# A change to a kernel

A Trainium2 kernel in raw Bass. Each change is traced through the code before it is run; then its result is given, and at the end why.

## The inputs

The reference program's inputs, by name, type and shape:

~~~text
x: float32 [2, 512, 32, 32]
L0_conv_bn1_g: float32 [512]
L0_conv_bn1_b: float32 [512]
L0_conv_bn2_g: float32 [512]
L0_conv_bn2_b: float32 [512]
L0_conv_qw: float32 [8, 64, 64]
L0_conv_kw: float32 [8, 64, 64]
L0_conv_vw: float32 [8, 64, 64]
L0_conv_out_w: float32 [512, 512]
L0_conv_out_b: float32 [512]
L0_conv_off_dw_w: float32 [64, 1, 6, 6]
L0_conv_off_dw_b: float32 [64]
L0_conv_off_pw_w: float32 [2, 64]
L0_conv_cpb_w1: float32 [2, 128]
L0_conv_cpb_b1: float32 [128]
L0_conv_cpb_w2: float32 [128, 128]
L0_conv_cpb_b2: float32 [128]
L0_conv_cpb_w3: float32 [128, 1]
L0_conv_cpb_b3: float32 [1]
L0_conv_mlp_w1: float32 [2048, 512]
L0_conv_mlp_b1: float32 [2048]
L0_conv_mlp_w2: float32 [512, 2048]
L0_conv_mlp_b2: float32 [512]
L1_conv_gn_w: float32 [512]
L1_conv_gn_b: float32 [512]
L1_conv_qkv_w: float32 [1536, 512]
L1_conv_qkv_b: float32 [1536]
L1_conv_proj_w: float32 [512, 512]
L1_conv_proj_b: float32 [512]
~~~

## The kernel

This version passes the check below. Parts that the changes do not touch are left out, as marked.

~~~python
import math
from contextlib import ExitStack
import numpy as np
import concourse.bass as bass
from concourse import mybir
B, C, HH, WW = 2, 512, 32, 32
T = HH * WW
P = 128
CC = C // P
G, DH = 8, 64
NCH = B * CC
HD = WD = 8
J = HD * WD
HALF = T // 2
HID = 4 * C
HC = HID // P
EPS = 1e-5
STEPS = J // 2
NG = 32
GCH = C // NG
_COLS = {}
def _col(name, width):
    at = sum(w for _, w in _COLS.values())
    _COLS[name] = (at, width)
for _n, _w in (("bn1_g", CC), ("bn1_b", CC), ("bn2_g", CC), ("bn2_b", CC), ("out_b", CC), ("mlp_b2", CC),
               ("gn_w", CC), ("gn_b", CC), ("proj_b", CC), ("mlp_b1", HC), ("q_b", CC), ("k_b", CC),
# ... lines 27 to 30 left out
SMALL = sum(w for _, w in _COLS.values())
_CONST = {}
# ... lines 33 to 35 left out
NCONST = sum(w for _, w in _CONST.values())
def deformable_then_attention(nc, x_d, small_d, const_d, onehot_d, qw_d, kw_d, vw_d, ow_d, w1_d, w2_d, qkw_d, vpw_d,
# ... lines 38 to 40 left out
    ACT = mybir.ActivationFunctionType
    ALU = mybir.AluOpType
    AX = mybir.AxisListType
    X = AX.X
    outer = ExitStack()
    with outer:
        def sb(ctx, name, shape, dt=fp32):
            return ctx.enter_context(nc.sbuf_tensor(name, shape, dt))
        def pb(ctx, name, shape):
            return ctx.enter_context(nc.psum_tensor(name, shape, fp32))
        def sem(ctx, name):
            return ctx.enter_context(nc.semaphore(name))
# ... lines 53 to 56 left out
        def sm(name, a=0, b=None):
            at, w = _COLS[name]
            return small[:, at + a:at + (w if b is None else b)]
        def co(name, a=0, b=None):
            at, w = _CONST[name]
            return const[:, at + a:at + (w if b is None else b)]
        ident = co("ident")
        ow = sb(outer, "ow", [P, CC, C])
# ... lines 65 to 67 left out
        with ExitStack() as l0:
# ... lines 69 to 72 left out
            with ExitStack() as a:
# ... lines 74 to 113 left out
                def _(sp):
                    sp.dma_start(small[:, :], small_d).then_inc(s_small, 16)
                    for cc in range(CC):
                        sp.dma_start(xs[:, cc, :, :], x_d[:, cc, :, :]).then_inc(s_x[cc], 16)
                        if cc == 0:
                            sp.dma_start(qw[:, :, :], qw_d).then_inc(s_qw, 16)
                            sp.dma_start(const[:, :], const_d).then_inc(s_w, 16)
                    sp.dma_start(kw[:, :, :], kw_d).then_inc(s_w, 16)
                    sp.dma_start(vw[:, :, :], vw_d).then_inc(s_w, 16)
                    sp.dma_start(ow[:, :, :], ow_d).then_inc(ow_in, 16)
                @block.tensor
                def _(pe):
                    pe.wait_ge(s_qw, 16)
                    pe.wait_ge(s_w, 48)
                    for i in range(NCH * 2):
                        n, h = i // 2, i % 2
                        b, cc = n % B, n // B
                        pe.wait_ge(s_xn, cc + 1)
                        if i >= 4:
                            pe.wait_ge(s_qc, i - 3)
                        nc.tensor.matmul(pq[:, i % 4, :], qw[:, cc, :], xn[:, cc, b, h * HALF:(h + 1) * HALF],
                                         start=True, stop=True).then_inc(s_q, 1)
                    for i in range(B * 8):
                        b, t = i // 8, i % 8
                        if i >= 4:
                            pe.wait_ge(s_tc, i - 3)
                        for cc in range(CC):
                            mm = nc.tensor.transpose(pt[:, i % 4, cc * P:(cc + 1) * P],
                                                     xn[:, cc, b, t * P:(t + 1) * P], ident)
                        mm.then_inc(s_t, 1)
                    pe.wait_ge(s_gelu, 1)
                    pe.wait_ge(s_qc, 2 * NCH)
                    dwf = dw[:, :, :, :].rearrange("p a b c -> p (a b c)")
                    pe.wait_ge(s_tc, B * 8)
                    for v, name in enumerate(("pw_feat", "pw_x", "pw_y")):
                        for par in range(2):
                            r = slice(par * DH, (par + 1) * DH)
                            o = pq[:, 2 * v + par, :] if v < 2 else pt[:, par, :]
                            at = _COLS[name][0]
                            nc.tensor.matmul(o, small[r, at:at + P], dwf[r, :], start=True, stop=True).then_inc(s_off, 1)
                    wtf = wt.rearrange("p t (a n j) -> p t a n j", a=2, n=NCH)
                    pe.wait_ge(s_wt, 8)
                    for n in range(NCH):
                        b, cc = n // CC, n % CC
                        for par in range(2):
                            r = slice(par * DH, (par + 1) * DH)
                            for t in range(8):
                                mm = nc.tensor.matmul(pt[r, 2, n * J:(n + 1) * J],
                                                      xnt[:, b, t, cc * P + par * DH:cc * P + (par + 1) * DH],
                                                      wtf[:, t, par, n, :], start=(t == 0), stop=(t == 7))
                    mm.then_inc(s_kv, 1)
                    pe.wait_ge(s_kvc, 2)
                    for n in range(NCH):
                        mm = nc.tensor.matmul(pt[:, 3, n * J:(n + 1) * J], kw[:, n % CC, :], kv[:, n, 0, :],
                                              start=True, stop=True)
                    mm.then_inc(s_k, 1)
                    pe.wait_ge(s_tanh, 6)
                    for n in range(NCH):
                        mm = nc.tensor.matmul(pq[:, n // 4, (n % 4) * P:(n % 4 + 1) * P],
                                              kv[:, n, :, :].rearrange("p a j -> p (a j)"), vw[:, n % CC, :],
                                              start=True, stop=True)
                    mm.then_inc(s_k, 1)
                @block.scalar
                def _(act):
                    for i in range(NCH * 2):
                        n, h = i // 2, i % 2
                        b, cc = n % B, n // B
                        act.wait_ge(s_q, i + 1)
                        nc.scalar.activation(q[:, b * CC + cc, h * HALF:(h + 1) * HALF], pq[:, i % 4, :],
                                             ACT.Copy).then_inc(s_qc, 1)
                    for i in range(B * 8):
                        act.wait_ge(s_t, i + 1)
                        nc.scalar.activation(xnt[:, i // 8, i % 8, :], pt[:, i % 4, :], ACT.Copy).then_inc(s_tc, 1)
                    dwf = dw[:, :, :, :].rearrange("p a b c -> p (a b c)")
                    act.wait_ge(s_dw, 1)
                    nc.scalar.activation(dwf, dwf, ACT.Gelu, bias=sm("dw_b")).then_inc(s_gelu, 1)
                    for v, dst in enumerate((th_f, th_x, th_y)):
                        for par in range(2):
                            act.wait_ge(s_off, 2 * v + par + 1)
                            o = pq[:, 2 * v + par, :] if v < 2 else pt[:, par, :]
                            nc.scalar.activation(dst[:, par * 512:(par + 1) * 512], o, ACT.Tanh).then_inc(s_tanh, 1)
                    act.wait_ge(s_f, 1)
                    nc.scalar.activation(s1, th_f, ACT.Abs).then_inc(s_fa, 1)
                    act.wait_ge(s_fa, 1)
                    nc.scalar.activation(s1, s1, ACT.Ln, bias=1.0).then_inc(s_fa, 1)
                    nc.scalar.activation(s2, th_f, ACT.Sign).then_inc(s_fa, 1)
                    act.wait_ge(s_f, 3)
                    act.wait_ge(s_fa, 3)
                    nc.scalar.activation(hx, th_x, ACT.Abs, bias=co("neg_ix")).then_inc(s_hy, 1)
                    for t in range(8):
                        if t == 0:
                            act.wait_ge(s_f, 4)
                            act.wait_ge(s_hy, 1)
                        if t >= 2:
                            act.wait_ge(s_hv, t)
                        nc.scalar.activation((th_x, s1)[t % 2], th_y, ACT.Abs, bias=co("neg_iy", t, t + 1)).then_inc(s_hy, 1)
                    act.wait_ge(s_kv, 1)
                    nc.scalar.activation(kv[:, :, 0, :], pt[:, 2, :].rearrange("p (n j) -> p n j", n=NCH),
                                         ACT.Copy).then_inc(s_kvc, 1)
                    act.wait_ge(s_k, 2)
                    for h in range(2):
                        nc.scalar.activation(vall[:, h * 4:(h + 1) * 4, :].rearrange("p a b -> p (a b)"), pq[:, h, :],
                                             ACT.Copy).then_inc(s_kc, 1)
                @block.vector
                def _(dve):
# ... lines 219 to 295 left out
            with ExitStack() as bctx:
# ... lines 297 to 349 left out
                LAST_M = STEPS - 1
                UN = 2 * STEPS
# ... lines 352 to 367 left out
                def _(sp):
                    sp.nop()
                @block.tensor
                def _(pe):
# ... lines 372 to 376 left out
                    def third(slot, pair_last):
                        for ih in range(2):
                            for jb in range(2):
                                at = ih * J + jb * 32
                                mm = nc.tensor.matmul(sim[at:at + 32, :], wz[:, slot, :], h2[:, slot, jb, ih, :],
                                                      start=False, stop=pair_last, skip_group_check=True)
                        mm.then_inc(l3_done, 1)
# ... lines 384 to 392 left out
                    def turn(r):
                        if not (isinstance(r, int) and r < 2):
                            pe.wait_ge(ao_done, 2 * r - 2)
                        for i in range(4):
                            mm = nc.tensor.transpose(miscf[:, i * P:(i + 1) * P], sims[:, i * P:(i + 1) * P], ident)
                        mm.then_inc(turned, 1)
# ... lines 399 to 467 left out
                def _(act):
                    def hi(u, jb):
                        nc.scalar.activation(h1h[:, u, :], p1[:, jb, :], ACT.Relu).then_inc(hi_done, 1)
# ... lines 471 to 476 left out
                    def exp(r):
                        act.wait_ge(shifted, r)
                        nc.scalar.activation(prob[:, :, :], prob[:, :, :], ACT.Exp).then_inc(exp_done, 1)
                    def copy_pt(r):
                        act.wait_ge(turned_back, r)
                        if not (isinstance(r, int) and r < 2):
                            act.wait_ge(pv_done, 2 * r - 2)
                        nc.scalar.activation(pts[:, :], miscf, ACT.Copy).then_inc(pt_copied, 1)
                    def copy_out(r, n, pp, ih):
                        act.wait_ge(pv_done, 2 * r - 1 + ih)
                        rr = slice(pp * DH, (pp + 1) * DH)
                        o = (ao[rr, n, ih * HALF:(ih + 1) * HALF] if isinstance(n, int) else
                             ao[rr, bass.ds(n, 1), ih * HALF:(ih + 1) * HALF].rearrange("p a t -> p (a t)"))
                        nc.scalar.activation(o, miscf[rr, :], ACT.Copy).then_inc(ao_done, 1)
                    def step(n, par, m, prev, nxt, parity=None):
                        sp_ = m % 2 if parity is None else parity
# ... lines 493 to 531 left out
                def _(dve):
                    def lo(u, jb):
                        nc.vector.scalar_tensor_tensor(out=h1l[:, u, :], in0=p1[:, jb, :], scalar=0.0,
                                                       in1=h1h[:, u, :].bitcast(fp32), op0=ALU.max,
                                                       op1=ALU.subtract).then_inc(lo_done, 1)
                    def window(m, slot):
                        at = _COLS["w3_window"][0] + 31
                        src = (small[:, at - m:at - m + 32] if isinstance(m, int) else
                               small[:, bass.ds(at - m, 32)])
                        nc.vector.tensor_copy(wz[:, slot, :], src).then_inc(wz_ready, 1)
                    def shift(r):
# ... lines 543 to 594 left out
                def _(pool):
                    pool.dma_start(onehot[:, :], onehot_d).then_inc(const_ready, 16)
                    nc.gpsimd.memset(vh[0:64, :, :].bitcast(fp32), 0.0).then_inc(rows_own, 1)
                    w1r = sm("w1_rows")[:, None, :].to_broadcast([P, 2, P])
                    b1r = sm("b1_rows")[:, None, :].to_broadcast([P, 2, P])
                    featf = feat[:, :, :, :].rearrange("p a n j -> p (a n j)")
                    def make_rows(n, par, m, slot):
                        s = (2 * n + par) * STEPS + m
                        own = 3 * s + 1
                        at = par * (NCH * J) + n * J + m
                        f = (featf[:, at:at + 33:32] if isinstance(at, int) else featf[:, bass.ds(at, 2, 32)])
                        if isinstance(s, int) and s == 0:
                            pool.wait_ge(rows_own, 1)
                        else:
                            pool.wait_ge(rows_ready, s)
                            pool.sem_inc(pool_held, 1)
                        nc.gpsimd.tensor_tensor(v1[:, :, :], w1r, f[:, :, None].to_broadcast([P, 2, P]), ALU.mult
                                                ).then_inc(rows_own, 1)
                        pool.wait_ge(rows_own, own + 1)
                        nc.gpsimd.tensor_tensor(v2[:, :, :], v1[:, :, :], b1r, ALU.add).then_inc(rows_own, 1)
                        pool.wait_ge(rows_own, own + 2)
                        nc.gpsimd.tensor_tensor(vh[64:P, :, :], v1[64:P, :, :],
                                                sm("b1_rows")[64:P, None, :].to_broadcast([64, 2, P]), ALU.add
                                                ).then_inc(rows_own, 1)
                        pool.wait_ge(rows_own, own + 3)
                        if not (isinstance(s, int) and s < 2):
                            pool.wait_ge(l1_done, 2 * s - 2)
                        nc.gpsimd.tensor_tensor(tsl[:, slot, :, :], v2[:, :, :], vh[:, :, :].bitcast(fp32),
                                                ALU.subtract).then_inc(rows_ready, 1)
                    def copy_queries(n, r, prev):
                        if prev:
                            pool.wait_ge(seed_done, r)
                            pool.sem_inc(pool_held, 1)
                        dyn = not isinstance(n, int)
                        qsrc = q[:, bass.ds(n, 1), :].rearrange("p a t -> p (a t)") if dyn else q[:, n, :]
                        ksrc = kall[:, bass.ds(n, 1), :].rearrange("p a t -> p (a t)") if dyn else kall[:, n, :]
                        nc.gpsimd.tensor_copy(qs[:, :], qsrc).then_inc(kq_ready, 1)
                        nc.gpsimd.tensor_copy(ks[:, :], ksrc).then_inc(kq_ready, 1)
                    def copy_values(r, pn, pp):
                        if not (isinstance(r, int) and r < 2):
                            pool.wait_ge(pv_done, 2 * r - 2)
                            pool.sem_inc(pool_held, 1)
                        vsrc = (vall[:, pn, pp * DH:(pp + 1) * DH] if isinstance(pn, int) else
                                vall[:, bass.ds(pn, 1), pp * DH:(pp + 1) * DH].rearrange("p a t -> p (a t)"))
                        nc.gpsimd.tensor_copy(vs[:, :], vsrc).then_inc(vs_ready, 1)
                    def step(n, par, m, prev, nxt, parity=None):
                        sp_ = m % 2 if parity is None else parity
                        r = 2 * n + par
                        make_rows(n, par, m, sp_)
                        if isinstance(m, int) and m == 0 and par == 0:
                            copy_queries(n, r, prev)
                        if isinstance(m, int) and m == 3 and prev:
                            copy_values(r, n if par == 1 else n - 1, 1 - par)
                    walk(pool, step)
                    copy_values(2 * NCH, NCH - 1, 1)
# ... lines 650 to 653 left out
        with ExitStack() as c:
            HPP = 2
            PARTS = HC // HPP
            NB = 2 * B
            PW = HPP * P
# ... lines 659 to 686 left out
            def _(sp):
                for e in range(PARTS):
                    if e > 0:
                        sp.wait_ge(split_lo, 2 * e)
                    sp.dma_start(raw1[:, :, :], w1_d[:, :, e * PW:(e + 1) * PW]).then_inc(raw_in, 16)
                    sp.dma_start(raw2[:, :, :], w2_d[:, e * HPP:(e + 1) * HPP, :]).then_inc(raw_in, 16)
                    if e == 1:
                        sp.wait_ge(sum_ready, D0)
                        sp.dma_start(qkw, qkw_d).then_inc(aw_in, 16)
                        sp.dma_start(vpw, vpw_d).then_inc(aw_in, 16)
                        sp.dma_start(pw[:, :, :], pw_d).then_inc(aw_in, 16)
            @block.gpsimd
            def _(pool):
                def split(e, par):
                    if not isinstance(e, int) or e >= 2:
                        pool.wait_ge(sum_ready, CC * NB * (e - 1) + D0)
                    pool.wait_ge(raw_in, 32 * e + 32)
                    pool.sem_inc(pool_held, 1)
                    nc.gpsimd.tensor_copy(up_h[:, par, :, :], raw1[:, :, :]).then_inc(split_hi, 1)
                    nc.gpsimd.tensor_copy(down_h[:, par, :, :], raw2[:, :, :]).then_inc(split_hi, 1)
                    for i, (lo, raw, hi) in enumerate(((up_l, raw1, up_h), (down_l, raw2, down_h))):
                        pool.wait_ge(split_hi, 2 * e + i + 1)
                        pool.sem_inc(pool_held, 1)
                        nc.gpsimd.tensor_tensor(lo[:, par, :, :], raw[:, :, :], hi[:, par, :, :].bitcast(fp32),
                                                ALU.subtract).then_inc(split_lo, 1)
                split(0, 0)
                split(1, 1)
                with pool.Fori(1, PARTS // 2) as r:
                    split(2 * r, 0)
                    split(2 * r + 1, 1)
            @block.tensor
            def _(pe):
                def hidden(e, par, k, s):
                    if k == 0:
                        pe.wait_ge(split_lo, 2 * e + 2)
                    for i in range(HPP):
                        pe.wait_ge(h_free, HPP * s + i + 1)
                        pe.sem_inc(pe_held, 1)
                        for n, (w, x) in enumerate(((up_h, xbh), (up_h, xbl), (up_l, xbh))):
                            for ci in range(CC):
                                mm = nc.tensor.matmul(pa[:, (HPP * k + i) % 4, :], w[:, par, ci, i * P:(i + 1) * P],
                                                      x[:, ci, k, :], start=(n == 0 and ci == 0),
                                                      stop=(n == 2 and ci == CC - 1))
                        mm.then_inc(h_ready, 1)
                def back(e, par, k, s):
                    pe.wait_ge(hdl_ready, HPP * s + HPP)
                    for oc in range(CC):
                        pe.wait_ge(summed, D0 + CC * s + oc - 3)
                        pe.sem_inc(pe_held, 1)
                        for n, (w, x) in enumerate(((down_h, hdh), (down_l, hdh), (down_h, hdl))):
                            for i in range(HPP):
                                mm = nc.tensor.matmul(pd[:, oc, :], w[:, par, i, oc * P:(oc + 1) * P],
                                                      x[:, k % 2, i, :], start=(n == 0 and i == 0),
                                                      stop=(n == 2 and i == HPP - 1))
                        mm.then_inc(sum_ready, 1)
                pe.wait_ge(ow_in, 16)
                for k in range(NB):
                    for oc in range(CC):
                        d = CC * k + oc
                        if d >= 4:
                            pe.wait_ge(summed, d - 3)
                        for ci in range(CC):
                            mm = nc.tensor.matmul(pd[:, oc, :], ow[:, ci, oc * P:(oc + 1) * P],
                                                  ao[:, k // 2 * CC + ci, (k % 2) * HALF:(k % 2 + 1) * HALF],
                                                  start=(ci == 0), stop=(ci == CC - 1))
                        mm.then_inc(sum_ready, 1)
                pe.wait_ge(xb_ready, CC)
                hidden(0, 0, 0, 0)
                pe.wait_ge(xb_ready, CC * NB)
                def two_parts(r, last):
                    for j in range(2 * NB):
                        s = 2 * NB * r + j
                        if not (last and j == 2 * NB - 1):
                            j1 = j + 1
                            hidden(2 * r + j1 // NB, j1 // NB % 2, j1 % NB, s + 1)
                        back(2 * r + j // NB, j // NB, j % NB, s)
                with pe.Fori(0, PARTS // 2 - 1) as r:
                    two_parts(r, False)
                two_parts(PARTS // 2 - 1, True)
            @block.scalar
            def _(act):
                act.sem_inc(h_free, 4)
                act.wait_ge(bn2_ready, 1)
                for k in range(NB):
                    for oc in range(CC):
                        act.wait_ge(summed, CC * k + oc + 1)
                        nc.scalar.activation(xbh[:, oc, k, :], xs[:, oc, k // 2, (k % 2) * HALF:(k % 2 + 1) * HALF],
                                             ACT.Identity, bias=sm("bn2_b", oc, oc + 1), scale=bn2_s[:, oc:oc + 1]
                                             ).then_inc(xbh_ready, 1)
                def part(e):
                    for k in range(NB):
                        s = NB * e + k
                        at = _COLS["mlp_b1"][0]
                        for i in range(HPP):
                            if not (isinstance(e, int) and s == 0):
                                act.wait_ge(hdl_ready, HPP * s + i - 1)
                            act.wait_ge(h_ready, HPP * s + i + 1)
                            act.sem_inc(act_held, 1)
                            bias = (small[:, at + HPP * e + i:at + HPP * e + i + 1] if isinstance(e, int) else
                                    small[:, bass.ds(HPP * e + (at + i), 1)])
                            nc.scalar.activation(gl[:, i, :], pa[:, (HPP * k + i) % 4, :], ACT.Gelu, bias=bias
                                                 ).then_inc(h_free, 1)
                            act.wait_ge(sum_ready, D0 + CC * s - CC)
                            act.wait_ge(h_free, 4 + HPP * s + i + 1)
                            act.sem_inc(act_held, 1)
                            nc.scalar.activation(hdh[:, k % 2, i, :], gl[:, i, :], ACT.Copy).then_inc(hdh_ready, 1)
                act.wait_ge(xb_ready, CC * NB)
                part(0)
                with act.Fori(1, PARTS) as e:
                    part(e)
            @block.vector
            def _(dve):
                def xk(oc, k):
                    return xs[:, oc, k // 2, (k % 2) * HALF:(k % 2 + 1) * HALF]
                nc.vector.tensor_scalar(bn2_s[:, :], sm("bn2_g"), 1.0 / math.sqrt(1.0 + EPS), None, ALU.mult
                                        ).then_inc(bn2_ready, 1)
                dve.wait_ge(bn2_ready, 1)
                for k in range(NB):
                    for oc in range(CC):
                        d = CC * k + oc
                        dve.wait_ge(sum_ready, d + 1)
                        nc.vector.scalar_tensor_tensor(out=xk(oc, k), in0=pd[:, oc, :], scalar=sm("out_b", oc, oc + 1),
                                                       in1=xk(oc, k), op0=ALU.add, op1=ALU.add).then_inc(summed, 1)
                        dve.wait_ge(summed, d + 1)
                        if d >= 2:
                            dve.wait_ge(xb_ready, d - 1)
                        nc.vector.tensor_scalar(xt[:, oc % 2, :], xk(oc, k), bn2_s[:, oc:oc + 1], sm("bn2_b", oc, oc + 1),
                                                ALU.mult, ALU.add).then_inc(xt_ready, 1)
                        dve.wait_ge(xt_ready, d + 1)
                        dve.wait_ge(xbh_ready, d + 1)
                        nc.vector.tensor_tensor(xbl[:, oc, k, :], xt[:, oc % 2, :], xbh[:, oc, k, :].bitcast(fp32),
                                                ALU.subtract).then_inc(xb_ready, 1)
                def hidden_rest(s, k):
                    for i in range(HPP):
                        dve.wait_ge(sum_ready, D0 + CC * s - CC)
                        dve.wait_ge(hdh_ready, HPP * s + i + 1)
                        dve.sem_inc(dve_held, 1)
                        nc.vector.tensor_tensor(hdl[:, k % 2, i, :], gl[:, i, :], hdh[:, k % 2, i, :].bitcast(fp32),
                                                ALU.subtract).then_inc(hdl_ready, 1)
                def add(s, k, last=False):
                    for oc in range(CC):
                        dve.wait_ge(sum_ready, D0 + CC * s + oc + 1)
                        dve.wait_ge(summed, D0 + CC * s + oc - (CC * NB - 1))
                        dve.sem_inc(dve_held, 1)
                        if last:
                            nc.vector.scalar_tensor_tensor(out=xk(oc, k), in0=pd[:, oc, :],
                                                           scalar=sm("mlp_b2", oc, oc + 1), in1=xk(oc, k),
                                                           op0=ALU.add, op1=ALU.add).then_inc(summed, 1)
                        else:
                            nc.vector.tensor_tensor(xk(oc, k), pd[:, oc, :], xk(oc, k), ALU.add).then_inc(summed, 1)
                    if last:
                        dve.wait_ge(summed, D0 + CC * s + CC)
                        for oc in range(CC):
                            ins = nc.vector.bn_stats(stats[:, k // 2, k % 2, oc, :], xk(oc, k))
                        ins.then_inc(stats_done, 1)
                def part(e, last):
                    for k in range(NB):
                        s = NB * e + k
                        hidden_rest(s, k)
                        if not (isinstance(e, int) and s == 0):
                            add(s - 1, (k - 1) % NB, last and k > 0)
                part(0, False)
                with dve.Fori(1, PARTS - 1) as e:
                    part(e, False)
                part(PARTS - 1, True)
                add(NB * PARTS - 1, NB - 1, True)
        with ExitStack() as d:
            att = sb(d, "att", [P, CC, T])
            xg = sb(d, "xg", [P, CC, T])
            qhl = sb(d, "qhl", [P, 2, 2, T], f32r)
            khh = sb(d, "khh", [P, 2, 2, T], f32r)
            kll = sb(d, "kll", [P, 2, 2, T], f32r)
            qlo = sb(d, "qlo", [P, T], f32r)
            va = sb(d, "va", [P, 8, C])
            pr = sb(d, "pr", [P, 4, T])
            ptr = (ao[:, CC + 2:CC + 4, :].rearrange("p a (b c) -> p a b c", c=P), sb(d, "ptr", [P, 2, 8, P]))
            mv = sb(d, "mv", [P, 2, CC * B])
            dev = sb(d, "dev", [P, CC * B])
            gsc = sb(d, "gsc", [P, CC, B])
            gbi = sb(d, "gbi", [P, CC, B])
            mvt = sb(d, "mvt", [P, CC * B, 2])
            rmax = sb(d, "rmax", [P, 4])
            rmx8 = sb(d, "rmx8", [P, 4])
            rsum = sb(d, "rsum", [P, 4])
            rinv = sb(d, "rinv", [P, 4])
            ps = pb(d, "ps", [P, 2, T])
            pp_ = pb(d, "pp_", [P, 2, HALF])
            po = pb(d, "po", [P, HALF])
            pq2 = pb(d, "pq2", [P, HALF])
            banks = [ps[:, i // 2, (i % 2) * HALF:(i % 2 + 1) * HALF] for i in range(4)]
            def made_in(c, t):
                return pq2[:, :] if c % CC or t in (0, 3) else pp_[:, t - 1, :]
            st_own = sem(d, "st_own")
            st_v = sem(d, "st_v")
            gm = sem(d, "gm")
            gd = sem(d, "gd")
            sq = sem(d, "sq")
            gready = sem(d, "gready")
            xg_ready = sem(d, "xg_ready")
            pj = sem(d, "pj")
            pj_used = sem(d, "pj_used")
            made = sem(d, "made")
            rounded = sem(d, "rounded")
            rest = sem(d, "rest")
            dup = sem(d, "dup")
            qk_done = sem(d, "qk_done")
            mx = sem(d, "mx")
            mx8 = sem(d, "mx8")
            ex = sem(d, "ex")
            ri = sem(d, "ri")
            nm = sem(d, "nm")
            tr = sem(d, "tr")
            tra = sem(d, "tra")
            trb = sem(d, "trb")
            pv = sem(d, "pv")
            pvc = sem(d, "pvc")
            fin = sem(d, "fin")
            stored = sem(d, "stored")
            block = d.enter_context(nc.Block())
            HP = CC
            TT = T // P
            UN2 = HP * TT * 2
            MAKE_AT = {2: 0, 4: 1, 6: 2, 8: 3}
            VT = 8
            @block.sync
            def _(sp):
                for b in range(B):
                    for hp in range(HP):
                        c = b * HP + hp
                        sp.wait_ge(rounded, 4 * (c + 1))
                        sp.wait_ge(rest, 4 * (c + 1))
                        for hh in range(2):
                            mine, other = slice(hh * DH, (hh + 1) * DH), slice((1 - hh) * DH, (2 - hh) * DH)
                            sp.dma_start(qhl[other, c % 2, hh, :].bitcast(fp32), qlo[mine, :].bitcast(fp32)).then_inc(dup, 16)
                            sp.dma_start(khh[other, c % 2, hh, :].bitcast(fp32), khh[mine, c % 2, hh, :].bitcast(fp32)).then_inc(dup, 16)
                            sp.dma_start(kll[other, c % 2, hh, :].bitcast(fp32), kll[mine, c % 2, hh, :].bitcast(fp32)).then_inc(dup, 16)
                    for i in range(8):
                        sp.wait_ge(fin, 8 * b + i + 1)
                        oc, th = i // 2, i % 2
                        sp.dma_start(out_d[:, oc, b, th * HALF:(th + 1) * HALF],
                                     xs[:, oc, b, th * HALF:(th + 1) * HALF]).then_inc(stored, 16)
                sp.wait_ge(stored, 16 * 8 * B)
            @block.tensor
            def _(pe):
                pe.wait_ge(gm, 1)
                nc.tensor.matmul(po[:, 0:CC * B], co("group_mean"), mv[:, 0, :], start=True, stop=True
                                 ).then_inc(gd, 1)
                pe.wait_ge(gm, 2)
                nc.tensor.matmul(pq2[:, 0:CC * B], co("group_mean"), dev[:, :], start=True, stop=True
                                 ).then_inc(gd, 1)
                pe.wait_ge(aw_in, 48)
                def project(b, i, lhs, rhs):
                    n = 2 * VT * b + i
                    if n >= 4:
                        pe.wait_ge(pj_used, n - 3)
                    for ci in range(CC):
                        mm = nc.tensor.matmul(banks[i % 4], lhs(ci), rhs(ci), start=(ci == 0), stop=(ci == CC - 1))
                    mm.then_inc(pj, 1)
                def make(c, t):
                    n = 4 * c + t
                    if c % HP == 0:
                        pe.wait_ge(*((gready, 1) if n == 0 else (rest, 4 * c if t < 3 else n - 2)))
                    else:
                        pe.wait_ge(rest, n)
                    at = (t // 2) * C + (c % HP) * P
                    for ci in range(CC):
                        mm = nc.tensor.matmul(made_in(c, t), qkw[:, ci, at:at + P], xg[:, ci, (t % 2) * HALF:(t % 2 + 1) * HALF],
                                              start=(ci == 0), stop=(ci == CC - 1))
                    mm.then_inc(made, 1)
                def scores(b, v):
                    u, c, tt, hh = b * UN2 + v, b * HP + v // 16, v // 2 % TT, v % 2
                    if v % 16 == 0:
                        pe.wait_ge(dup, 96 * (c + 1))
                    if v >= 2:
                        pe.wait_ge(ex, u - 1)
                    else:
                        pe.wait_ge(pj_used, 2 * VT * b + VT)
                    for sh in range(2):
                        cols = slice(sh * HALF, (sh + 1) * HALF)
                        nc.tensor.matmul(ps[:, hh, cols], qhl[:, c % 2, hh, tt * P:(tt + 1) * P], khh[:, c % 2, hh, cols],
                                         start=True, stop=False)
                        mm = nc.tensor.matmul(ps[:, hh, cols], qhl[:, c % 2, hh, tt * P:(tt + 1) * P],
                                              kll[:, c % 2, hh, cols], start=False, stop=True)
                    mm.then_inc(qk_done, 1)
                def turn(b, v):
                    u = b * UN2 + v
                    pe.wait_ge(nm, u + 1)
                    if u > 0:
                        pe.wait_ge(tra, u)
                        pe.wait_ge(trb, u)
                    for st in range(8):
                        mm = nc.tensor.transpose(pp_[:, st // 4, (st % 4) * P:(st % 4 + 1) * P],
                                                 pr[:, u % 4, st * P:(st + 1) * P], ident)
                        if st % 4 == 3:
                            mm.then_inc(tr, 1)
                def weighted(b, g, part):
                    hp, n = g // TT, b * (UN2 // 2) + g
                    if part == 0:
                        pe.wait_ge(tra, 2 * n + 2)
                        pe.wait_ge(trb, 2 * n + 2)
                        if n % 4 == 0 and n > 0:
                            pe.wait_ge(pvc, n // 4)
                    for st in range(4 * part, 4 * part + 4):
                        for hh in range(2):
                            at = (2 * hp + hh) * DH
                            mm = nc.tensor.matmul(po[hh * DH:(hh + 1) * DH, (n % 4) * P:(n % 4 + 1) * P],
                                                  va[:, st, at:at + DH], ptr[n % 2][:, hh, st, :],
                                                  start=(st == 0), stop=(st == 7), skip_group_check=True)
                    if part == 1:
                        mm.then_inc(pv, 1)
                for b in range(B):
                    pe.wait_ge(xg_ready, CC * (b + 1))
                    for t in range(4):
                        make(b * HP, t)
                    for i in range(VT):
                        project(b, i, lambda ci: xg[:, ci, i * P:(i + 1) * P], lambda ci: vpw[:, ci, :])
                    for v in range(UN2):
                        scores(b, v)
                        if v >= 6:
                            weighted(b, v // 2 - 3, v % 2)
                        if v >= 2:
                            turn(b, v - 2)
                        if v % 16 in MAKE_AT and v // 16 < HP - 1:
                            make(b * HP + v // 16 + 1, MAKE_AT[v % 16])
                    weighted(b, UN2 // 2 - 3, 0)
                    turn(b, UN2 - 2)
                    weighted(b, UN2 // 2 - 3, 1)
                    turn(b, UN2 - 1)
                    for g in (UN2 // 2 - 2, UN2 // 2 - 1):
                        weighted(b, g, 0)
                        weighted(b, g, 1)
                    pe.wait_ge(pvc, (UN2 // 8) * (b + 1))
                    for i in range(8):
                        oc, th = i // 2, i % 2
                        project(b, VT + i, lambda ci: pw[:, ci, oc * P:(oc + 1) * P],
                                lambda ci: att[:, ci, th * HALF:(th + 1) * HALF])
            @block.scalar
            def _(act):
                act.wait_ge(sq, 1)
                nc.scalar.activation(gsc[:, :, :], gsc[:, :, :], ACT.Sqrt).then_inc(sq, 1)
                def round_(c, t):
                    n = 4 * c + t
                    act.wait_ge(made, n + 1)
                    dst, bias = (qhl, "q_b") if t < 2 else (khh, "k_b")
                    for hh in range(2):
                        mine = slice(hh * DH, (hh + 1) * DH)
                        at = _COLS[bias][0] + c % HP
                        ins = nc.scalar.activation(dst[mine, c % 2, hh, (t % 2) * HALF:(t % 2 + 1) * HALF],
                                                   made_in(c, t)[mine, :],
                                                   ACT.Identity, bias=small[mine, at:at + 1])
                    ins.then_inc(rounded, 1)
                def half_copy(b, v):
                    u = b * UN2 + v
                    act.wait_ge(tr, 2 * u + 1)
                    if u >= 4:
                        act.wait_ge(pv, (u - 4) // 2 + 1)
                    nc.scalar.activation(ptr[u // 2 % 2][:, u % 2, 0:4, :], pp_[:, 0, :].rearrange("p (a b) -> p a b", a=4),
                                         ACT.Copy).then_inc(tra, 1)
                def out_copy(b, g):
                    n = b * (UN2 // 2) + g
                    act.wait_ge(pv, n + 1)
                    nc.scalar.activation(att[:, g // TT, (g // 4 % 2) * HALF:(g // 4 % 2 + 1) * HALF], po[:, :],
                                         ACT.Copy).then_inc(pvc, 1)
                for b in range(B):
                    act.wait_ge(gready, 1)
                    for cc in range(CC):
                        if b > 0:
                            act.wait_ge(pj_used, 2 * VT * b)
                        nc.scalar.activation(xg[:, cc, :], xs[:, cc, b, :], ACT.Identity, bias=gbi[:, cc, b:b + 1],
                                             scale=gsc[:, cc, b:b + 1]).then_inc(xg_ready, 1)
                    for t in range(4):
                        round_(b * HP, t)
                    for v in range(UN2):
                        u = b * UN2 + v
                        if v >= 2:
                            half_copy(b, v - 2)
                        act.wait_ge(mx8, u + 1)
                        if u >= 4:
                            act.wait_ge(tr, 2 * u - 6)
                        nc.scalar.activation(pr[:, u % 4, :], ps[:, u % 2, :], ACT.Exp, bias=rmx8[:, u % 4:u % 4 + 1],
                                             scale=DH ** -0.5, accum_out=rsum[:, u % 4:u % 4 + 1]).then_inc(ex, 1)
                        if v % 16 - 1 in MAKE_AT and v // 16 < HP - 1:
                            round_(b * HP + v // 16 + 1, MAKE_AT[v % 16 - 1])
                        if v >= 6 and v % 2 == 1 and (v // 2 - 3) % 4 == 3:
                            out_copy(b, v // 2 - 3)
                    half_copy(b, UN2 - 2)
                    half_copy(b, UN2 - 1)
                    out_copy(b, UN2 // 2 - 1)
            @block.vector
            def _(dve):
                own = 0
                def chain(ins):
                    nonlocal own
                    own += 1
                    ins.then_inc(st_v, 1)
                    dve.wait_ge(st_v, own)
                for i in range(CC * B):
                    last = nc.vector.bn_aggr(mvt[:, i, :], stats[:, i % B, :, i // B, :])
                chain(last)
                nc.vector.tensor_copy(mv[:, 0, :], mvt[:, :, 0]).then_inc(gm, 1)
                dve.wait_ge(gd, 1)
                chain(nc.vector.tensor_tensor(mv[:, 1, :], po[:, 0:8], mvt[:, :, 0], ALU.subtract))
                chain(nc.vector.tensor_tensor(mv[:, 1, :], mv[:, 1, :], mv[:, 1, :], ALU.mult))
                nc.vector.tensor_tensor(dev[:, :], mv[:, 1, :], mvt[:, :, 1], ALU.add).then_inc(gm, 1)
                dve.wait_ge(gd, 2)
                gs = gsc[:, :, :].rearrange("p a b -> p (a b)")
                nc.vector.tensor_scalar(gs, pq2[:, 0:8], EPS, None, ALU.add).then_inc(sq, 1)
                dve.wait_ge(sq, 2)
                chain(nc.vector.reciprocal(gs, gs))
                chain(nc.vector.tensor_tensor(gsc[:, :, :], gsc[:, :, :], sm("gn_w")[:, :, None].to_broadcast([P, CC, B]),
                                              ALU.mult))
                gb = gbi[:, :, :].rearrange("p a b -> p (a b)")
                chain(nc.vector.tensor_tensor(gb, gs, po[:, 0:8], ALU.mult))
                nc.vector.tensor_tensor(gbi[:, :, :], sm("gn_b")[:, :, None].to_broadcast([P, CC, B]), gbi[:, :, :],
                                        ALU.subtract).then_inc(gready, 1)
                def keep_rest(c, t):
                    n = 4 * c + t
                    dve.wait_ge(rounded, n + 1)
                    if t == 0 and c > 0:
                        dve.wait_ge(dup, 96 * c)
                    cols = slice((t % 2) * HALF, (t % 2 + 1) * HALF)
                    for hh in range(2):
                        mine = slice(hh * DH, (hh + 1) * DH)
                        at = _COLS["q_b" if t < 2 else "k_b"][0] + c % HP
                        hi = (qhl if t < 2 else khh)[mine, c % 2, hh, cols]
                        lo = qlo[mine, cols] if t < 2 else kll[mine, c % 2, hh, cols]
                        ins = nc.vector.scalar_tensor_tensor(out=lo, in0=made_in(c, t)[mine, :], scalar=small[mine, at:at + 1],
                                                             in1=hi.bitcast(fp32), op0=ALU.add, op1=ALU.subtract)
                    ins.then_inc(rest, 1)
                def half_copy(b, v):
                    u = b * UN2 + v
                    dve.wait_ge(tr, 2 * u + 2)
                    if u >= 4:
                        dve.wait_ge(pv, (u - 4) // 2 + 1)
                    nc.vector.tensor_copy(ptr[u // 2 % 2][:, u % 2, 4:8, :], pp_[:, 1, :].rearrange("p (a b) -> p a b", a=4)
                                          ).then_inc(trb, 1)
                def inverse(b, v):
                    u = b * UN2 + v
                    w = slice(u % 4, u % 4 + 1)
                    dve.wait_ge(ex, u + 1)
                    if u >= 4:
                        dve.wait_ge(nm, u - 3)
                    nc.vector.reciprocal(rinv[:, w], rsum[:, w]).then_inc(ri, 1)
                for b in range(B):
                    for t in range(4):
                        keep_rest(b * HP, t)
                    for i in range(VT):
                        dve.wait_ge(pj, 2 * VT * b + i + 1)
                        nc.vector.tensor_tensor(va[:, i, :], banks[i % 4], sm("v_b"), ALU.add).then_inc(pj_used, 1)
                    for v in range(UN2):
                        u = b * UN2 + v
                        w = slice(u % 4, u % 4 + 1)
                        dve.wait_ge(qk_done, u + 1)
                        nc.vector.tensor_reduce(rmax[:, w], ps[:, u % 2, :], X, ALU.max, negate=True).then_inc(mx, 1)
                        dve.wait_ge(mx, u + 1)
                        if u >= 4:
                            dve.wait_ge(ex, u - 3)
                        nc.vector.tensor_scalar(rmx8[:, w], rmax[:, w], DH ** -0.5, None, ALU.mult).then_inc(mx8, 1)
                        if v >= 1:
                            inverse(b, v - 1)
                        if v >= 2:
                            half_copy(b, v - 2)
                        if v % 16 - 1 in MAKE_AT and v // 16 < HP - 1:
                            keep_rest(b * HP + v // 16 + 1, MAKE_AT[v % 16 - 1])
                    inverse(b, UN2 - 1)
                    half_copy(b, UN2 - 2)
                    half_copy(b, UN2 - 1)
                    for i in range(8):
                        oc, th = i // 2, i % 2
                        cols = slice(th * HALF, (th + 1) * HALF)
                        dve.wait_ge(pj, 2 * VT * b + VT + i + 1)
                        dve.wait_ge(xg_ready, CC * (b + 1))
                        nc.vector.scalar_tensor_tensor(out=xs[:, oc, b, cols], in0=banks[i % 4],
                                                       scalar=sm("proj_b", oc, oc + 1), in1=xg[:, oc, cols],
                                                       op0=ALU.add, op1=ALU.add).then_inc(pj_used, 1)
                        dve.wait_ge(pj_used, 2 * VT * b + VT + i + 1)
                        dve.sem_inc(fin, 1)
            @block.gpsimd
            def _(pool):
                for u in range(B * UN2):
                    pool.wait_ge(ri, u + 1)
                    nc.gpsimd.tensor_scalar(pr[:, u % 4, :], pr[:, u % 4, :], rinv[:, u % 4:u % 4 + 1],
                                            1.0, ALU.mult, ALU.mult).then_inc(nm, 1)
def kernel(**inputs):
    import concourse.bacc as bacc
    from concourse import mybir as _mybir
    from concourse.bass_utils import run_bass_kernel_spmd
    def arr(name):
        return np.asarray(inputs[name])
    L0, L1 = "L0_conv_", "L1_conv_"
    cols = lambda v, k: v.reshape(k, P).T
    small = np.zeros((P, SMALL), np.float32)
    def put(name, v):
        at, w = _COLS[name]
        small[:, at:at + w] = v
    for name, key, k in (("bn1_g", L0 + "bn1_g", CC), ("bn1_b", L0 + "bn1_b", CC), ("bn2_g", L0 + "bn2_g", CC),
                         ("bn2_b", L0 + "bn2_b", CC), ("out_b", L0 + "out_b", CC), ("mlp_b2", L0 + "mlp_b2", CC),
                         ("gn_w", L1 + "gn_w", CC), ("gn_b", L1 + "gn_b", CC), ("proj_b", L1 + "proj_b", CC),
                         ("mlp_b1", L0 + "mlp_b1", HC)):
        put(name, cols(arr(key), k))
    qkv_b = arr(L1 + "qkv_b").reshape(G, 3, DH)
    put("q_b", cols(qkv_b[:, 0].reshape(C), CC))
    put("k_b", cols(qkv_b[:, 1].reshape(C), CC))
    put("v_b", np.broadcast_to(qkv_b[:, 2].reshape(1, C), (P, C)))
    both = lambda v: np.concatenate([v, v], axis=0)
    put("dw_w", both(arr(L0 + "off_dw_w").reshape(DH, 36)))
    put("dw_b", both(arr(L0 + "off_dw_b").reshape(DH, 1)))
    put("cpb_b2", arr(L0 + "cpb_b2").reshape(P, 1))
    put("cpb_b3", np.broadcast_to(arr(L0 + "cpb_b3").reshape(1, 1), (P, 1)))
    w3 = np.zeros((P, 63), np.float32)
    w3[:, 31] = arr(L0 + "cpb_w3")[:, 0]
    put("w3_window", w3)
    put("cpb_w2", arr(L0 + "cpb_w2"))
    w1c = arr(L0 + "cpb_w1")
    axis = (np.arange(P) // 32) % 2
    put("w1_rows", w1c[axis])
    b1_rows = np.zeros((P, P), np.float32)
    b1_rows[axis == 1] = arr(L0 + "cpb_b1")
    put("b1_rows", b1_rows)
    pwo = arr(L0 + "off_pw_w")
    put("pw_feat", both(pwo[axis].T))
    put("pw_x", both(pwo[np.zeros(P, int)].T))
    put("pw_y", both(pwo[np.ones(P, int)].T))
    const = np.zeros((P, NCONST), np.float32)
    def putc(name, v):
        at, w = _CONST[name]
        const[:, at:at + w] = v
    p = np.arange(P)
    j = np.arange(J)
    putc("ident", np.eye(P, dtype=np.float32))
    putc("grid_x", np.broadcast_to(j % WD, (P, J)))
    putc("grid_y", np.broadcast_to(j // WD, (P, J)))
    putc("grid_feat", np.where(axis[:, None] == 0, j % WD, j // WD))
    putc("query_pos", (np.float32(2.0) * (p % 32).astype(np.float32) / np.float32(WW - 1) - np.float32(1.0))[:, None])
    putc("neg_ix", -(p % 32)[:, None])
    putc("neg_iy", -(4 * np.arange(8)[None, :] + (p // 32)[:, None]))
    putc("group_mean", (p[:, None] // GCH == p[None, :] // GCH) / GCH)
    i = np.arange(T)
    onehot = np.zeros((P, T), np.float32)
    for part in range(2):
        onehot[part * 64 + i % WW, i] = 1
        onehot[part * 64 + 32 + i // WW, i] = 1
    def diagonal(w):
        o = np.zeros((P, CC, P), np.float32)
        for g in range(G):
            a = (g % 2) * DH
            o[a:a + DH, g // 2, a:a + DH] = w[g].T
        return o
    rows = lambda w, k: w.reshape(k, P, -1).transpose(1, 0, 2)
    qkv_w = arr(L1 + "qkv_w").reshape(G, 3, DH, C)
    qk_w = np.concatenate([qkv_w[:, 0].reshape(C, C).T, qkv_w[:, 1].reshape(C, C).T], axis=1)
    data = [
        ("x", arr("x").reshape(B, CC, P, T).transpose(2, 1, 0, 3)),
        ("small", small), ("const", const), ("onehot", onehot),
        ("qw", diagonal(arr(L0 + "qw"))), ("kw", diagonal(arr(L0 + "kw"))), ("vw", diagonal(arr(L0 + "vw"))),
        ("ow", rows(arr(L0 + "out_w").T, CC)), ("w1", rows(arr(L0 + "mlp_w1").T, CC)),
        ("w2", rows(arr(L0 + "mlp_w2").T, HC)), ("qkw", rows(qk_w, CC)),
        ("vpw", rows(qkv_w[:, 2].reshape(C, C).T, CC)), ("pw", rows(arr(L1 + "proj_w").T, CC)),
    ]
    nc = bacc.Bacc("TRN2", target_bir_lowering=False, num_devices=1)
    arrays, args = {}, []
    for name, a in data:
        a = np.ascontiguousarray(a)
        arrays[f"in_{name}"] = a
        args.append(nc.dram_tensor(f"in_{name}", a.shape, _mybir.dt.from_np(a.dtype), kind="ExternalInput").ap())
    out = nc.dram_tensor("out", (P, CC, B, T), _mybir.dt.float32, kind="ExternalOutput").ap()
    deformable_then_attention(nc, *args, out)
    r = run_bass_kernel_spmd(nc, [arrays], core_ids=[0])
    got = r.results[0]["out"]
    return np.ascontiguousarray(got.transpose(2, 1, 0, 3)).reshape(B, C, HH, WW)
~~~

## The check

Each version is built for the chip and then run in the instruction-level simulator with its race detector on. The run must end, and the outputs must be finite and agree with the reference within bounds. A version can fail by a data race, a semaphore race, a deadlock, NaN or inf, wrong values, a read of memory that it has not written, or a refusal by the build. The simulator fills memory that was never written with NaN and refuses most reads of bytes that still belong to an earlier tile.

## Change 1, to the kernel above

~~~diff
--- before.py
+++ after.py
@@ -1002,19 +1002,19 @@
                         project(b, i, lambda ci: xg[:, ci, i * P:(i + 1) * P], lambda ci: vpw[:, ci, :])
                     for v in range(UN2):
                         scores(b, v)
-                        if v >= 6:
-                            weighted(b, v // 2 - 3, v % 2)
+                        if v >= 5:
+                            weighted(b, (v - 5) // 2, 1 - v % 2)
                         if v >= 2:
                             turn(b, v - 2)
                         if v % 16 in MAKE_AT and v // 16 < HP - 1:
                             make(b * HP + v // 16 + 1, MAKE_AT[v % 16])
-                    weighted(b, UN2 // 2 - 3, 0)
+                    weighted(b, UN2 // 2 - 3, 1)
                     turn(b, UN2 - 2)
-                    weighted(b, UN2 // 2 - 3, 1)
+                    weighted(b, UN2 // 2 - 2, 0)
                     turn(b, UN2 - 1)
-                    for g in (UN2 // 2 - 2, UN2 // 2 - 1):
-                        weighted(b, g, 0)
-                        weighted(b, g, 1)
+                    weighted(b, UN2 // 2 - 2, 1)
+                    weighted(b, UN2 // 2 - 1, 0)
+                    weighted(b, UN2 // 2 - 1, 1)
                     pe.wait_ge(pvc, (UN2 // 8) * (b + 1))
                     for i in range(8):
                         oc, th = i // 2, i % 2
@@ -1058,6 +1058,8 @@
                         round_(b * HP, t)
                     for v in range(UN2):
                         u = b * UN2 + v
+                        if v >= 12 and (v - 12) % 8 == 0:
+                            out_copy(b, v // 2 - 3)
                         if v >= 2:
                             half_copy(b, v - 2)
                         act.wait_ge(mx8, u + 1)
@@ -1067,8 +1069,6 @@
                                              scale=DH ** -0.5, accum_out=rsum[:, u % 4:u % 4 + 1]).then_inc(ex, 1)
                         if v % 16 - 1 in MAKE_AT and v // 16 < HP - 1:
                             round_(b * HP + v // 16 + 1, MAKE_AT[v % 16 - 1])
-                        if v >= 6 and v % 2 == 1 and (v // 2 - 3) % 4 == 3:
-                            out_copy(b, v // 2 - 3)
                     half_copy(b, UN2 - 2)
                     half_copy(b, UN2 - 1)
                     out_copy(b, UN2 // 2 - 1)
~~~

### Trace

1. Hunks.
- Hunk 1a, PE loop: `weighted(b, (v - 5) // 2, 1 - v % 2)` from v = 5; touches `po`, `va`, `ptr`, `tra`, `trb`, `pvc`, `pv`.
- Hunk 1b, PE tail: the order becomes w(29,1), turn(62), w(30,0), turn(63), w(30,1), w(31,0), w(31,1).
- Hunk 2, ACT: `out_copy(b, v // 2 - 3)` at the top of v = 12, 20, ..., before `half_copy` and the Exp; touches `po`, `att`, `pv`, `pvc`.
- Hunk 3: the old `out_copy` at the end of v = 13, 21, ... is removed, with its `pv` wait, which moves along with the call.

2. Constants: HP = 4, TT = 8, UN2 = 64, 32 groups per batch, n = 32b + g. `turn(u)` adds 2 to `tr`; each `half_copy` adds 1 to `tra` or `trb`.

3. Coverage on PE. v = 5 gives (0,0), v = 6 gives (0,1), v = 7 gives (1,0), v = 62 gives (28,1), v = 63 gives (29,0). The tail supplies (29,1), (30,0), (30,1), (31,0), (31,1). Each group runs part 0 and then part 1 once, so `pv` still reaches 32 per batch. Group g has part 0 at v = 2g+5 and part 1 at v = 2g+6.

4. Accumulation bits in `po`. No other matmul into `po` lies between part 0 and part 1: `scores` writes `ps`, `turn` writes `pp_`, `make` writes `pq2` inside the loop (c % CC ≠ 0). The two hh groups use partitions 0-63 and 64-127, which are different quadrants. The Trainium skill, "PSUM — Partial Sum Buffer", says `first_mm` clears bits only over the bank and the quadrants written, and leaves data alone. Earlier groups' columns survive.

5. Can `pe.wait_ge(tra, 2 * n + 2)` in part 0 be met? It needs `half_copy(2g+1)`, which ACT and DVE issue at their v = 2g+3. That copy waits on `tr` ≥ 2u+1 or 2u+2, supplied by `turn(2g+1)`, which PE issues at v = 2g+3, before v = 2g+5. It also waits on `pv` ≥ (u-4)//2+1 = g-1, that is w(g-2,1) at PE v = 2g+2. DVE at v = 2g+3 first needs `qk_done` from `scores(2g+3)`, also earlier. No cycle arises here.

6. The moved `out_copy`, b = 0, v = 12: g = 3, `act.wait_ge(pv, n + 1)` asks for 4, supplied by w(3,1) at PE v = 12. PE at v = 12 runs `scores(12)` first, with `pe.wait_ge(ex, u - 1)` = 11, the Exp of u = 10 from ACT v = 10. w(3,0) at v = 11 needs `tra` ≥ 8 (ACT v = 9). `turn(9)` at v = 11 needs `nm` ≥ 10: pool(9), `ri` ≥ 10, `inverse(9)` at DVE v = 10, `ex` ≥ 10. It also needs `tra`, `trb` ≥ 9 from v = 10. `make` at PE v ≤ 8 needs `rest`, produced at v ≤ 7. Everything precedes ACT v = 12, so `pv` reaches 4.

7. PE v = 13 runs `scores(13)` (`ex` ≥ 12, ACT v = 11) and then w(4,0) with `pe.wait_ge(pvc, n // 4)` = 1, met by the copy of step 6. That wait keeps the next write to `po` behind the ACT read. The read itself follows `pv` ≥ 4, attached to the last matmul of group 3; the Trainium skill, "TensorE: Matmul & The Clock Gate", states that matmuls complete in program order. The `po` bank is therefore never shared in time.

8. Middle trip with a make nearby: ACT v = 20, g = 7, `pv` ≥ 8. PE v = 18 has `make(c=2, t=0)` waiting on `rest` ≥ 8, done by DVE v = 9. `keep_rest(2,0)` at DVE v = 19 needs `rounded` from ACT v = 19. PE v = 20 orders `scores`, w(7,1), `turn(18)`, `make`, so w(7,1) comes before the `rest` ≥ 9 wait. `scores(20)` needs `ex` ≥ 19, from ACT v = 18. No wait reaches past ACT v = 19.

9. Count of copies: v = 12, 20, ..., 60 gives g = 3, 7, ..., 27, seven copies, plus `out_copy(b, UN2 // 2 - 1)`. That makes 8 per batch, matching `pe.wait_ge(pvc, (UN2 // 8) * (b + 1))`. The `att` indices depend only on g and are the same set as before.

10. Overwrite of `ptr`. `half_copy(u)` writes `ptr[u // 2 % 2]`, last read by group u//2 - 2, and waits for `pv` ≥ (u-4)//2+1, the completion of exactly that group. For u = 4, `pv` ≥ 1 comes from PE v = 6 while ACT issues at v = 6; `scores(6)` needs only `ex` ≥ 5. The read side is held by `tra`, `trb` ≥ 2n+2 in part 0, which covers the slices st 4-7 that part 1 reads.

11. Tail, b = 0. PE v = 63: w(29,0) needs `tra` ≥ 60, then `turn(61)`. w(29,1) brings `pv` to 30. `turn(62)` needs `nm` ≥ 63 (`inverse(62)` at DVE v = 63) and `tra`, `trb` ≥ 62 (`half_copy(61)` at v = 63, `pv` ≥ 29). w(30,0) needs 62 as well. `turn(63)` needs `tra` ≥ 63: `half_copy(62)` waits on `tr` from `turn(62)` and `pv` ≥ 30, both already issued. It needs `nm` ≥ 64 from `inverse(63)`, which sits before the DVE tail copies. w(31,0) needs 64: `half_copy(63)` waits on `pv` ≥ 30 and `turn(63)`. All are met.

12. Batch boundary, b = 1. w(0,0) has n = 32 and waits on `pvc` ≥ 8, already passed. `va` is rewritten by DVE after `pj`, from projections that PE issues after all batch-0 `weighted`. Is `va` complete at v = 5? `scores(0)` waits on `pj_used` ≥ 2·VT·b + VT, all eight `va` writes. The `att` rewrite at ACT v = 12 follows `act.wait_ge(pj_used, 2 * VT * b)`, which follows the batch-0 projections that read it.

13. Semaphores. Thresholds are unchanged and each of `pv`, `pvc`, `tra`, `trb`, `tr` has one incrementing engine in a fixed sequence. The ACT neighbours of the moved copy, Exp(11) and `half_copy(10)`, touch `ps`, `pr`, `pp_`, `ptr`, not `po` or `att`. Successive `att` writes cover disjoint columns or rows.

14. `pp_` as `made_in` for c % CC = 0: `make(4, t)` waits on `rest` only, but follows `pvc` ≥ 8, which needs `pv` ≥ 32 and hence `tra`, `trb` ≥ 64. The new tail keeps that chain.

15. Forecast. No cycle, uncovered access or count mismatch was found. The riskiest new access is the ACT read of `po` at v = 12, wedged between w(3,1) and w(4,0); `act.wait_ge(pv, n + 1)` and `pe.wait_ge(pvc, n // 4)` close it on both sides. The version should pass.

Verdict before the run: it passes the check (chance of passing: 93 in 100).

### Result

The version passed the check.

## Why change 1 passed

A near version failed with a data race:

~~~text
PsumBankConflict: PSUM bank conflict (core 0): Activation READ(po) and the earlier PE WRITE(po) both use PSUM bank 6, partitions 0-31, and nothing orders them: the earlier instruction is PE instruction #12461 and engine Activation is only synchronized with PE instructions through #12444.
Prior Instruction I-8469 :  PE Matmult out=[dt.float32@po_set+256:[[512, 64], [1, 128]]] in=[dt.float32@ao_set+6400:[[8192, 128], [1, 128]], dt.float32@va_set+1024:[[4096, 128], [1, 64]]] start_tensor_calc=False stop_tensor_calc=False tile_size=(128, 64) tile_position=(0, 0) 
[cut]
~~~

From that version to this one (the hunks that bear on the fault; one other is left out):

~~~diff
--- before.py
+++ after.py
@@ -985,6 +985,6 @@
                         pe.wait_ge(tra, 2 * n + 2)
                         pe.wait_ge(trb, 2 * n + 2)
-                        if n % 2 == 0 and n >= 4:
-                            pe.wait_ge(pvc, n // 2 - 1)
+                        if n % 4 == 0 and n > 0:
+                            pe.wait_ge(pvc, n // 4)
                     for st in range(4 * part, 4 * part + 4):
                         for hh in range(2):
@@ -1046,6 +1046,6 @@
                     n = b * (UN2 // 2) + g
                     act.wait_ge(pv, n + 1)
-                    to, at = (g - 1) % TT * P, (g - 1) % 4 * P
-                    nc.scalar.activation(att[:, g // TT, to:to + 2 * P], po[:, at:at + 2 * P], ACT.Copy).then_inc(pvc, 1)
+                    nc.scalar.activation(att[:, g // TT, (g // 4 % 2) * HALF:(g // 4 % 2 + 1) * HALF], po[:, :],
+                                         ACT.Copy).then_inc(pvc, 1)
                 for b in range(B):
                     act.wait_ge(gready, 1)
@@ -1059,4 +1059,6 @@
                     for v in range(UN2):
                         u = b * UN2 + v
+                        if v >= 12 and (v - 12) % 8 == 0:
+                            out_copy(b, v // 2 - 3)
                         if v >= 2:
                             half_copy(b, v - 2)
@@ -1066,11 +1068,8 @@
                         nc.scalar.activation(pr[:, u % 4, :], ps[:, u % 2, :], ACT.Exp, bias=rmx8[:, u % 4:u % 4 + 1],
                                              scale=DH ** -0.5, accum_out=rsum[:, u % 4:u % 4 + 1]).then_inc(ex, 1)
-                        if v >= 8 and v % 4 == 0:
-                            out_copy(b, v // 2 - 3)
                         if v % 16 - 1 in MAKE_AT and v // 16 < HP - 1:
                             round_(b * HP + v // 16 + 1, MAKE_AT[v % 16 - 1])
                     half_copy(b, UN2 - 2)
                     half_copy(b, UN2 - 1)
-                    out_copy(b, UN2 // 2 - 3)
                     out_copy(b, UN2 // 2 - 1)
             @block.vector
~~~

The weak point is `po`, a single PSUM bank that PE writes and ACT reads. The deciding rule comes from the Trainium skill, "PSUM — Partial Sum Buffer", and the message agrees with it: two engines on one bank × quadrant collide even on disjoint columns.

Here `out_copy` reads `po[:, :]` at ACT v = 12, after `act.wait_ge(pv, n + 1)` = 4. The next PE write, group 4 part 0 at v = 13, sits behind `pe.wait_ge(pvc, n // 4)` = 1. The read is fenced on both sides, and the same holds for every fourth group.

The near version copied `po[:, at:at + 2 * P]` at `v % 4 == 0` from v = 8, and its PE wait `n // 2 - 1` applied only from `n >= 4`. In the message, `po_set+256` gives n % 4 = 2, and `va_set+1024` gives st = 2 with hp = 0.

The pair is likely group 2 part 0 (at PE v = 9 if the near version's PE loop, which is not printed, matches this one) and the copy of g = 1, which reads columns 0-255 after `pv` ≥ 2 only. Group 2 waited on no `pvc`. Group 6 also fits the offsets: it waited for `pvc` ≥ 2, the copy of g = 3, and not for the copy of g = 5, which also reads columns 0-255. The columns differed but bank 6 was shared. Neither version's behaviour on a chip is shown (not run).

The trace in hindsight. The forecast was right. Steps 6 and 7 decided it. Step 6 showed that `pv` reaches 4 without needing anything from ACT v = 12. Step 7 showed that `pe.wait_ge(pvc, n // 4)` holds group 4 behind the moved read of `po`, which is the ordering the near version lacked.



The counts in steps 3, 5, 8, 9 and 11 recount as written: eight copies per batch, and `pv` thresholds 29, 30, 30 in the tail. No step rested on left-out lines or a guess. The trace left no doubt open, and the result confirms for the simulator that the earlier `weighted` schedule forms no wait cycle.

To carry over. When a PSUM evacuation or the matmuls feeding it are moved in time, check that the reader waits for the last matmul into that bank × quadrant and that the next matmul there waits for that same read, even when the columns are disjoint. Then run the counts by hand to confirm the earlier wait can be met without the waiting engine's later work.
